# A change to a kernel

A Trainium2 kernel in raw Bass. Each change is traced through the code before it is run; then its result is given, and at the end why.

## The inputs

The reference program's inputs, by name, type and shape:

~~~text
x: float32 [8, 128, 256]
ctx_2048: float32 [8, 128, 256]
mask_BxS2_bk0: bool [8, 128]
L0_attn_Wq: float32 [256, 256]
L0_attn_bq: float32 [256]
L0_attn_Wk: float32 [256, 64]
L0_attn_bk: float32 [64]
L0_attn_Wv: float32 [256, 64]
L0_attn_bv: float32 [64]
L0_attn_Wo: float32 [64, 256]
L0_attn_bo: float32 [256]
L0_ffn_w_gate_up: float32 [1408, 256]
L0_ffn_w_down: float32 [256, 704]
~~~

## The kernel

This version passes the check below. Parts that the changes do not touch are left out, as marked.

~~~python
from contextlib import ExitStack
import numpy as np
import concourse.bass as bass
from concourse import mybir
F32 = mybir.dt.float32
F32R = mybir.dt.float32r
BF16 = mybir.dt.bfloat16
I16 = mybir.dt.int16
U8 = mybir.dt.uint8
ALU = mybir.AluOpType
ACT = mybir.ActivationFunctionType
AX = mybir.AxisListType
N_Q, N_KV = 16, 4
LN_EPS = 1e-5
QMAX = 127.0
Q_EPS = 1e-8
MASKED = -1e30
ATTENTION = (0, 1, 2, 3, 4)
FFN = (0, 1, 2, 3, 4, 5)
def rope_table(tokens, d):
    inv_freq = (1.0 / np.float32(10000.0) ** (np.arange(d // 2, dtype=np.float32) * np.float32(2.0) / np.float32(d)))
    emb = np.arange(tokens, dtype=np.float32)[:, None] * inv_freq.astype(np.float32)[None, :]
    cos, sin = np.cos(emb), np.sin(emb)
    return np.concatenate([cos, cos, -sin, sin], axis=1).astype(np.float32)
def decoder_layer(nc, x, ctx_in, mask, Wq, bq, Wk, bk, Wv, bv, Wo, bo, w_gu, w_down, rope, out):
    B, T, D = x.shape
    P = 128
    G = N_Q // N_KV
    H = N_KV
    DH = D // N_Q
    CKV = H * DH
    DC = D // P
    FF = w_down.shape[1]
    WT = 2 * FF // P
    FH = FF // 2
    FC = -(-FF // P)
    FL = FF - (FC - 1) * P
    QKV = 3 * CKV
    W1_FIRST = 4
    SELF_SCALE = 1.0 / float(np.sqrt(np.float32(DH)))
    CROSS_SCALE = 1.0 / float(np.sqrt(np.float32(D)))
    assert T == P and B % 2 == 0 and 2 * FF % P == 0 and FH <= 512 and WT == B + 3
    with ExitStack() as stack:
        def sb(name, shape, dt=F32):
            return stack.enter_context(nc.sbuf_tensor(name, shape, dt))
        ident = sb("ident", [P, P])
        ident_b = sb("ident_b", [P, P], BF16)
        causal = sb("causal", [P, H, T], BF16)
        ones = sb("ones", [P, P])
        ones_b = sb("ones_b", [3, P], BF16)
        exp_first = sb("exp_first", [1, 1])
        big_row = sb("big_row", [1, P], BF16)
        pow_exp = sb("pow_exp", [P, B])
        rope_sb = sb("rope_sb", [P, 4 * (DH // 2)])
        wq_raw = sb("wq_raw", [P, DC, D])
        wk_raw = sb("wk_raw", [P, DC, CKV])
        wqkv = sb("wqkv", [P, DC, QKV])
# ... lines 58 to 83 left out
        ln1_mv = sb("ln1_mv", [P, B, 2])
        ln1_var = sb("ln1_var", [P, B])
        ln1_negmean = sb("ln1_negmean", [P, B])
        ln1_affine = sb("ln1_affine", [P, B, 2])
        ln1_now = [sb(f"ln1_now{i}", [P, 2]) for i in range(2)]
        xn1 = [sb(f"xn1_{i}", [P, D]) for i in range(2)]
        xn1_T = sb("xn1_T", [P, DC, T])
        rot_cos = sb("rot_cos", [P, 2 * CKV])
        rot_sin = sb("rot_sin", [P, 2 * CKV])
        qk_rot = sb("qk_rot", [P, 2 * CKV])
        v_ones = [sb(f"v_ones{i}", [P, H, DH + 1]) for i in range(2)]
        head_block = sb("head_block", [CKV, H, T])
        qk_T = [sb(f"qk_T{i}", [CKV, 2, T]) for i in range(2)]
        k_block = [sb(f"k_block{i}", [CKV, H, T]) for i in range(2)]
        s_negmax = sb("s_negmax", [P, H])
        s_shifted = sb("s_shifted", [P, H, T])
        p_self = [sb(f"p_self{i}", [P, H, T]) for i in range(2)]
        p_self_T = sb("p_self_T", [P, H, T])
        y_rsum = sb("y_rsum", [P, H])
        y_aug = sb("y_aug", [P, CKV + 1])
        y_T = sb("y_T", [CKV + 1, T])
        x1_sum = sb("x1_sum", [P, 1])
        x1_negmean = [sb(f"x1_negmean{i}", [P, 1]) for i in range(2)]
# ... lines 107 to 139 left out
        h_amax = sb("h_amax", [P, 1])
        h_max_scaled = sb("h_max_scaled", [P, 1])
        h_scale = [sb(f"h_scale{i}", [P, 1]) for i in range(2)]
        h_scale_d = [sb(f"h_scale_d{i}", [P, 1]) for i in range(2)]
        h_inv = sb("h_inv", [P, 1])
        h_factor = [sb(f"h_factor{i}", [P, 1]) for i in range(2)]
        h_int = sb("h_int", [P, FF], I16)
        h_T = sb("h_T", [P, FC, T], BF16)
        ffn = [sb(f"ffn{i}", [P, D]) for i in range(2)]
        bank = [stack.enter_context(nc.psum_tensor(f"bank{i}", [P, 512], F32)) for i in range(8)]
        ps_lnw = bank[0]
        ps_qkv = bank[1]
        ps_c = bank[2]
        ps_s = bank[3]
        ps_p = bank[4]
        ps_y = bank[5]
        ps_xc = bank[6]
        ps_r = bank[7]
        YT0, YO0 = P, 2 * P
        ps_w2 = [bank[1], bank[3]]
        ps_w2_row = bank[4]
        ps_x = bank[0]
        ps_gate = [bank[1], bank[3]]
        ps_up = [bank[4], bank[5]]
        ps_h = bank[6]
        ps_d = bank[2]
        names = """waits_passed ident_zero ident_ready ident_b_ready causal_zero causal_ready const_ready pow_exp_ready
            wqkv_q wqkv_ready bias_q b_parts_ready excluded_ready any_valid_ready valid_psum valid_ready
            ln1_stats_done ln1_mv_done ln1_var_ready ln1_rstd_done ln1_ready exp_loaded b_step ln1_now_ready zeros_ready
            xn1_ready xn1_transposed xn1_T_ready qkv_done rot_cos_done rot_sin_done qk_ready v_ready
            qk_transposed qk_T_ready k_block_ready head_rows head_block_ready
            scores_done negmax_done shifted_ready p_ready p_transposed p_T_ready y_done y_rsum_done y_ready
            y_transposed y_T_ready attn_done x1_ready
            x1_negmean_done x1_sumsq_done ln2_var_done ln2_rstd_ready c_scale_ready xc_ready xc_transposed xc_T_ready
            cross_scores_done cross_negmax_done cross_bias_ready cross_p_ready cross_p_transposed cross_p_T_ready
            readout_done cross_rsum_done cross_factor_done x2_ready
            w1_amax_done w1_scale_done w1_inv_ready w1_int_ready w1_q_ready w1_transposed w1_hi_ready w1_lo_ready
            w2_amax_done w2_scale_done w2_inv_ready w2_int_ready w2_diag_ready w2_transposed w2_evacuated w2_T_ready
            w2_row_done w2_row_ready
            ln3_stats_done ln3_mv_done ln3_var_ready ln3_rstd_ready xn3_ready x_amax_done x_scale_done x_scale_h_ready x_inv_ready
            x_int_ready x_transposed x_T_ready gate_done up_done gate_ready up_ready hid_ready
# ... lines 181 to 183 left out
        s = {n: stack.enter_context(nc.semaphore(n)) for n in names}
        x_in_loaded = [stack.enter_context(nc.semaphore(f"x_in_loaded{i}")) for i in range(2)]
        ctx_loaded = [stack.enter_context(nc.semaphore(f"ctx_loaded{i}")) for i in range(2)]
        out_stored = [stack.enter_context(nc.semaphore(f"out_stored{i}")) for i in range(2)]
        def done(eng, name, j):
            eng.wait_ge(s[name], j + 1)
        def free(eng, name, j, back=1):
            if type(j) is int and j < back:
                return
            eng.wait_ge(s[name], j + 1 - back)
        def passed(eng):
            eng.sem_inc(s["waits_passed"], 1)
        def at(half, u, back):
            q = (u - back) // 2
            return 2 * half + (u - back), (u - back) % 2, half + q
        block = stack.enter_context(nc.Block())
        @block.sync
        def _(sp):
            def load_x(j, par):
                sp.dma_start(x_in[par][:, :], x[j]).then_inc(x_in_loaded[par], 16)
            def load_ctx(j, par):
                sp.dma_start(ctx_sb[par][:, :], ctx_in[j]).then_inc(ctx_loaded[par], 16)
            load_x(0, 0)
            sp.dma_start(b_raw[:, 0:D], bq.unsqueeze(0).to_broadcast([3, D])).then_inc(s["bias_loaded"], 16)
            sp.dma_start(b_raw[:, D:D + CKV], bk.unsqueeze(0).to_broadcast([3, CKV])).then_inc(s["bias_loaded"], 16)
            sp.dma_start(b_raw[:, D + CKV:D + 2 * CKV], bv.unsqueeze(0).to_broadcast([3, CKV])).then_inc(s["bias_loaded"], 16)
            sp.dma_start(wq_raw[:, :, :], Wq.rearrange("(c p) n -> p c n", p=P)).then_inc(s["wqkv_loaded"], 16)
            sp.dma_start(wk_raw[:, :, :], Wk.rearrange("(c p) n -> p c n", p=P)).then_inc(s["wqkv_loaded"], 16)
# ... lines 212 to 216 left out
            sp.dma_start(resid[:, :, :], x.rearrange("b t d -> t b d")).then_inc(s["resid_loaded"], 16)
            sp.dma_start(mask_row[:, :], mask.rearrange("b t -> (b t)").unsqueeze(0)).then_inc(s["mask_loaded"], 16)
            sp.dma_start(wo_aug[0:CKV, :], Wo).then_inc(s["wo_loaded"], 16)
            sp.dma_start(wo_aug[CKV:CKV + 1, :], bo.unsqueeze(0)).then_inc(s["wo_loaded"], 16)
            sp.dma_start(w1_raw[:, W1_FIRST:WT, :], w1_tiles[:, W1_FIRST:WT, :]).then_inc(s["w1_loaded"], 16)
            load_ctx(0, 0)
# ... lines 223 to 247 left out
        def _(pe):
            def transpose_xn1(half, u):
                k, par, n = at(half, u, 0)
                free(pe, "w1_lo_ready", 2 * k if type(k) is int and k < 3 else k + 3)
                done(pe, "xn1_ready", k)
                for c in range(DC):
                    last = nc.tensor.transpose(ps_lnw[:, c * T:(c + 1) * T], xn1[par][:, c * P:(c + 1) * P], ident[:, :])
                last.then_inc(s["xn1_transposed"], 1)
# ... lines 256 to 266 left out
                for c in range(DC):
                    last = nc.tensor.matmul(ps_qkv[:, 0:QKV], xn1_T[:, c, :], wqkv[:, c, :],
                                            start=False, stop=c == DC - 1)
                last.then_inc(s["qkv_done"], 1)
            def transpose_qk(half, u):
                k, _, _ = at(half, u, 0)
                done(pe, "qk_ready", k)
                passed(pe)
                for i in range(2):
                    last = nc.tensor.transpose(ps_qkv[0:CKV, D + i * T:D + (i + 1) * T],
                                               qk_rot[:, i * CKV:(i + 1) * CKV], ident[:, :])
                last.then_inc(s["qk_transposed"], 1)
            def self_scores(half, u):
                j, par, _ = at(half, u, 0)
                nc.tensor.matmul(ps_s[:, :], ident_b[:, :], causal[:, :, :], start=True, stop=False)
                done(pe, "k_block_ready", j)
                nc.tensor.matmul(ps_s[:, :], qk_T[par][:, 0, :], k_block[par][:, :, :],
                                 start=False, stop=True).then_inc(s["scores_done"], 1)
            def transpose_p(half, u):
                j, par, _ = at(half, u, 1)
                done(pe, "p_ready", j)
                for h in range(H):
                    last = nc.tensor.transpose(ps_p[:, h * T:(h + 1) * T], p_self[par][:, h, :], ident[:, :])
                last.then_inc(s["p_transposed"], 1)
            def weigh_values(half, u):
                j, par, _ = at(half, u, 1)
                done(pe, "p_T_ready", j)
                free(pe, "x1_ready", j)
                for h in range(H):
                    last = nc.tensor.matmul(ps_y[:, h * (DH + 1):(h + 1) * (DH + 1)], p_self_T[:, h, :],
                                            v_ones[par][:, h, :], start=True, stop=True)
                last.then_inc(s["y_done"], 1)
            def transpose_y(half, u):
                j, _, _ = at(half, u, 2)
                done(pe, "y_ready", j)
                nc.tensor.transpose(ps_y[0:CKV + 1, YT0:YT0 + T], y_aug[:, :], ident[:, :]).then_inc(s["y_transposed"], 1)
            def project_out(half, u):
                j, _, _ = at(half, u, 2)
                done(pe, "y_T_ready", j)
                nc.tensor.matmul(ps_y[:, YO0:YO0 + D], y_T[:, :], wo_aug[:, :],
                                 start=True, stop=True).then_inc(s["attn_done"], 1)
            def transpose_xc(half, u):
                j, par, n = at(half, u, 3)
                done(pe, "xc_ready", j)
                pe.wait_ge(ctx_loaded[par], 16 * (n + 1))
                for c in range(DC):
                    nc.tensor.transpose(ps_xc[:, c * T:(c + 1) * T], xc[par][:, c * P:(c + 1) * P], ident[:, :])
                for c in range(DC):
                    last = nc.tensor.transpose(ps_xc[:, D + c * T:D + (c + 1) * T],
                                               ctx_sb[par][:, c * P:(c + 1) * P], ident[:, :])
                last.then_inc(s["xc_transposed"], 1)
            def cross_scores(half, u):
                j, _, _ = at(half, u, 3)
                done(pe, "xc_T_ready", j)
                nc.tensor.matmul(ps_c[:, 0:T], big_row[0:1, :], excluded[0:1, bass.ds(j * T, T)], start=True, stop=False)
                for c in range(DC):
                    last = nc.tensor.matmul(ps_c[:, 0:T], xc_T[:, c, :], xc_T[:, DC + c, :],
                                            start=False, stop=c == DC - 1)
                last.then_inc(s["cross_scores_done"], 1)
            def transpose_cross_p(half, u):
                j, par, _ = at(half, u, 4)
                done(pe, "cross_p_ready", j)
                nc.tensor.transpose(ps_r[:, 0:T], p_cross[par][:, :], ident[:, :]).then_inc(s["cross_p_transposed"], 1)
            def readout(half, u):
                j, par, _ = at(half, u, 4)
                done(pe, "cross_p_T_ready", j)
                nc.tensor.matmul(ps_r[:, D:2 * D], p_cross_T[:, :], ctx_sb[par][:, :],
                                 start=True, stop=True).then_inc(s["readout_done"], 1)
            def attention_slot(half, u, stages=ATTENTION, tiles=()):
                if 2 in stages:
                    transpose_y(half, u)
                if 4 in stages:
                    transpose_cross_p(half, u)
                if 0 in stages:
                    transpose_xn1(half, u)
                if 2 in stages:
                    project_out(half, u)
                if 0 in stages:
                    project(half, u)
                if 3 in stages:
                    transpose_xc(half, u)
                if 1 in stages:
                    transpose_p(half, u)
                for o, par in tiles:
                    transpose_w1(o, par)
                if 0 in stages:
                    transpose_qk(half, u)
                if 4 in stages:
                    readout(half, u)
                if 3 in stages:
                    cross_scores(half, u)
                if 1 in stages:
                    weigh_values(half, u)
                if 0 in stages:
                    self_scores(half, u)
            def ps16(ps):
                return ps[:, :].bitcast(BF16)
# ... lines 364 to 367 left out
            pe.wait_ge(s["ident_b_ready"], 1)
            pe.wait_ge(s["causal_ready"], 1)
            attention_slot(0, 0, (0,), [(0, 0), (1, 1)])
            attention_slot(0, 1, (0, 1), [(2, 0), (3, 1)])
            pe.wait_ge(s["wo_loaded"], 32)
            attention_slot(1, 0, (0, 1, 2), [(4, 0), (5, 1)])
            pe.wait_ge(s["any_valid_ready"], 1)
            nc.tensor.matmul(ps_r[:, 0:B], ones[0:1, :], any_valid[0:1, :], start=True, stop=True).then_inc(s["valid_psum"], 1)
            pe.wait_ge(s["excluded_ready"], 1)
            attention_slot(1, 1, (0, 1, 2, 3), [(6, 0)])
# ... lines 378 to 391 left out
            nc.tensor.matmul(ps_w2_row[:, 0:D], ones[:, :], w2_diag[:, :, :],
                             start=True, stop=True).then_inc(s["w2_row_done"], 1)
            def transpose_x(half, u):
                k, par, _ = at(half, u, 0)
# ... lines 396 to 461 left out
        def _(act):
            def evacuate_xn1(half, u):
                k, _, _ = at(half, u, 0)
                done(act, "xn1_transposed", k)
                nc.scalar.copy(xn1_T[:, :, :], ps_lnw[:, 0:D].rearrange("p (c t) -> p c t", c=DC)).then_inc(s["xn1_T_ready"], 1)
            def upper_w1(o):
                done(act, "w1_transposed", o)
                nc.scalar.copy(w1_hi[:, :, bass.ds(o * P, P)],
                               ps_lnw[:, D:2 * D].rearrange("p (c t) -> p c t", c=DC)).then_inc(s["w1_hi_ready"], 1)
            def evacuate_qk(half, u):
                k, par, _ = at(half, u, 0)
                done(act, "qk_transposed", k)
                nc.scalar.copy(qk_T[par][:, :, :], ps_qkv[0:CKV, D:2 * D].rearrange("p (i t) -> p i t", i=2)).then_inc(s["qk_T_ready"], 1)
            def exp_self(half, u):
                j, par, _ = at(half, u, 1)
                done(act, "shifted_ready", j)
                nc.scalar.activation(p_self[par][:, :, :], s_shifted[:, :, :], ACT.Exp, scale=SELF_SCALE).then_inc(s["p_ready"], 1)
            def evacuate_p(half, u):
                j, _, _ = at(half, u, 1)
                done(act, "p_transposed", j)
                nc.scalar.copy(p_self_T[:, :, :], ps_p[:, :].rearrange("p (h t) -> p h t", h=H)).then_inc(s["p_T_ready"], 1)
            def evacuate_y(half, u):
                j, _, _ = at(half, u, 2)
                done(act, "y_transposed", j)
                nc.scalar.copy(y_T[:, :], ps_y[0:CKV + 1, YT0:YT0 + T]).then_inc(s["y_T_ready"], 1)
            def centre(half, u):
                j, par, _ = at(half, u, 2)
                done(act, "x1_negmean_done", j)
                nc.scalar.activation(xc[par][:, :], resid[:, j, :], ACT.Identity, bias=x1_negmean[par][:, 0:1]).then_inc(s["xc_ready"], 1)
            def square(half, u):
                j, par, _ = at(half, u, 2)
                nc.scalar.activation(x1_square[:, :], resid[:, j, :], ACT.Square, bias=x1_negmean[par][:, 0:1],
                                     accum_out=x1_sumsq[par][:, 0:1]).then_inc(s["x1_sumsq_done"], 1)
            def evacuate_xc(half, u):
                j, _, _ = at(half, u, 3)
                done(act, "xc_transposed", j)
                nc.scalar.copy(xc_T[:, :, :], ps_xc[:, :].rearrange("p (c t) -> p c t", c=2 * DC)).then_inc(s["xc_T_ready"], 1)
            def exp_cross(half, u):
                j, par, _ = at(half, u, 3)
                done(act, "cross_bias_ready", j)
                nc.scalar.activation(p_cross[par][:, :], ps_c[:, 0:T], ACT.Exp, bias=c_bias[:, 0:1], scale=c_scale[par][:, 0:1],
                                     accum_out=c_sum[par][:, 0:1]).then_inc(s["cross_p_ready"], 1)
            def evacuate_cross_p(half, u):
                j, _, _ = at(half, u, 4)
                done(act, "cross_p_transposed", j)
                nc.scalar.copy(p_cross_T[:, :], ps_r[:, 0:T]).then_inc(s["cross_p_T_ready"], 1)
            def quantise_w1(o, par):
                done(act, "w1_inv_ready", o)
                free(act, "w1_q_ready", o, 2)
                nc.scalar.mul(w1_int[par][:, :], w1_raw[:, o, :], w1_inv[par][:, 0:1]).then_inc(s["w1_int_ready"], 1)
            def attention_slot(half, u, stages=ATTENTION, tiles=()):
                if 2 in stages:
                    evacuate_y(half, u)
                if 4 in stages:
                    evacuate_cross_p(half, u)
                if 0 in stages:
                    evacuate_xn1(half, u)
                for o, par in tiles:
                    quantise_w1(o, par)
                if 1 in stages:
                    exp_self(half, u)
                if 3 in stages:
                    evacuate_xc(half, u)
                for o, par in tiles:
                    upper_w1(o)
                if 0 in stages:
                    evacuate_qk(half, u)
                if 1 in stages:
                    evacuate_p(half, u)
                if 2 in stages:
                    centre(half, u)
                    square(half, u)
                if 3 in stages:
                    exp_cross(half, u)
# ... lines 536 to 549 left out
            def quantise_h(half, u):
                j, par, _ = at(half, u, 3)
                free(act, "h_transposed", j)
                done(act, "h_factor_ready", j)
                nc.scalar.mul(h_int[:, :], hid[par][:, :], h_factor[par][:, 0:1]).then_inc(s["h_int_ready"], 1)
            def evacuate_x(half, u):
                j, _, _ = at(half, u, 1)
                free(act, "up_done", j)
                done(act, "x_transposed", j)
                nc.scalar.copy(x_int_T[:, :, :], ps_x[:, 0:D // 2].bitcast(I16).rearrange("p (c t) -> p c t", c=DC)).then_inc(s["x_T_ready"], 1)
            def silu_gate(half, u):
                j, par, _ = at(half, u, 1)
                done(act, "gate_done", j)
                for i in range(2):
                    last = nc.scalar.activation(gate[par][:, i, :], ps_gate[i][:, 0:FH], ACT.Silu, scale=x_scale[par][:, 0:1])
                last.then_inc(s["gate_ready"], 1)
            def evacuate_up(half, u):
                j, par, _ = at(half, u, 1)
                done(act, "up_done", j)
                for i in range(2):
                    last = nc.scalar.copy(up[par][:, i, :], ps_up[i][:, 0:FH])
                last.then_inc(s["up_ready"], 1)
            def quantise_x(half, u):
                j, par, _ = at(half, u, 0)
                done(act, "x_inv_ready", j)
                nc.scalar.mul(x_int[par][:, :], xn3[par][:, :], x_inv[par][:, 0:1]).then_inc(s["x_int_ready"], 1)
# ... lines 576 to 602 left out
        @block.vector
        def _(dve):
            def broadcast(ap, n):
                return ap.unsqueeze(2).to_broadcast([ap.shape[0], ap.shape[1], n])
            nc.vector.memset(ones[:, :], 1.0).then_inc(s["const_ready"], 1)
            nc.vector.memset(ones_b[:, :], 1.0).then_inc(s["const_ready"], 1)
            nc.vector.memset(big_row[:, :], -MASKED).then_inc(s["const_ready"], 1)
            nc.vector.memset(pow_exp[:, :], -0.5).then_inc(s["pow_exp_ready"], 1)
            nc.vector.memset(y_aug[:, :], 1.0)
            for i in range(2):
                last = nc.vector.memset(v_ones[i][:, :, :], 1.0)
            last.then_inc(s["zeros_ready"], 1)
            def stats_1(first, n, count):
                dve.wait_ge(s["ln1_stats_done"], n)
                for j in range(first, n):
                    last = nc.vector.bn_aggr(ln1_mv[:, j, :], ln1_stats[:, j, :])
                last.then_inc(s["ln1_mv_done"], 1)
                dve.wait_ge(s["ln1_mv_done"], count)
                nc.vector.tensor_scalar(ln1_negmean[:, first:n], ln1_mv[:, first:n, 0], -1.0, None, ALU.mult)
                nc.vector.tensor_scalar(ln1_var[:, first:n], ln1_mv[:, first:n, 1], LN_EPS, None, ALU.add).then_inc(s["ln1_var_ready"], 1)
            dve.wait_ge(x_in_loaded[0], 16)
            nc.vector.bn_stats(ln1_stats[:, 0, :], x_in[0][:, :]).then_inc(s["ln1_stats_done"], 1)
            stats_1(0, 1, 1)
            dve.wait_ge(s["ident_ready"], 1)
            nc.vector.tensor_copy(ident_b[:, :], ident[:, :]).then_inc(s["ident_b_ready"], 1)
            dve.wait_ge(s["bias_loaded"], 48)
            for h in range(H):
# ... lines 630 to 637 left out
            for i in range(2):
# ... lines 639 to 641 left out
                nc.vector.tensor_tensor(rests[i + 1][:, :], rests[i][:, :], b_upper[:, :], ALU.subtract).then_inc(s["b_step"], 1)
            nc.vector.tensor_scalar(b_sum[:, :], b_qkv[:, :], ident[0:3, 0:1], None, ALU.mult).then_inc(s["b_step"], 1)
            dve.wait_ge(s["b_step"], 6)
            nc.vector.scalar_tensor_tensor(b_sum[:, :], b_rest[0][:, :], ident[0:3, 1:2], b_sum[:, :], ALU.mult, ALU.add).then_inc(s["b_step"], 1)
            dve.wait_ge(s["b_step"], 7)
            nc.vector.scalar_tensor_tensor(b_parts[:, :], b_rest[1][:, :], ident[0:3, 2:3], b_sum[:, :],
                                           ALU.mult, ALU.add).then_inc(s["b_parts_ready"], 1)
            dve.wait_ge(s["wqkv_loaded"], 48)
            for c in range(DC):
# ... lines 651 to 657 left out
            last.then_inc(s["wqkv_ready"], 1)
            dve.wait_ge(x_in_loaded[1], 16)
            nc.vector.bn_stats(ln1_stats[:, 1, :], x_in[1][:, :]).then_inc(s["ln1_stats_done"], 1)
            stats_1(1, 2, 2)
            cos_hf = rope_sb[:, 0:DH].unsqueeze(1).to_broadcast([P, 2 * H, DH])
            sin_thf = rope_sb[:, DH:2 * DH].rearrange("p (t f) -> p t f", t=2)
            heads = ps_qkv[:, 0:2 * CKV].rearrange("p (h d) -> p h d", d=DH)
            swapped = ps_qkv[:, 0:2 * CKV].rearrange("p (h t f) -> p t h f", t=2, f=DH // 2)
            rs = rot_sin[:, :].rearrange("p (h t f) -> p t h f", t=2, f=DH // 2)
            def rotate_parts(half, u):
                k, par, _ = at(half, u, 0)
                done(dve, "qkv_done", k)
                nc.vector.tensor_tensor(rot_cos[:, :].rearrange("p (h d) -> p h d", d=DH), heads, cos_hf,
                                        ALU.mult).then_inc(s["rot_cos_done"], 1)
                for t in range(2):
                    last = nc.vector.tensor_tensor(rs[:, t], swapped[:, 1 - t],
                                                   sin_thf[:, t].unsqueeze(1).to_broadcast([P, 2 * H, DH // 2]), ALU.mult)
                last.then_inc(s["rot_sin_done"], 1)
                nc.vector.tensor_copy(v_ones[par][:, :, 0:DH],
                                      ps_qkv[:, 2 * CKV:QKV].rearrange("p (h d) -> p h d", h=H)).then_inc(s["v_ready"], 1)
            def rotate_sum(half, u):
                k, _, _ = at(half, u, 0)
                done(dve, "rot_sin_done", k)
                nc.vector.tensor_tensor(qk_rot[:, :], rot_cos[:, :], rot_sin[:, :], ALU.add).then_inc(s["qk_ready"], 1)
            scores = ps_s[:, :].rearrange("p (h t) -> p h t", h=H)
            def max_scores(half, u):
                j, _, _ = at(half, u, 1)
                done(dve, "scores_done", j)
                nc.vector.tensor_reduce(s_negmax[:, :], scores, AX.X, ALU.max, negate=True).then_inc(s["negmax_done"], 1)
            def shift_scores(half, u):
                j, _, _ = at(half, u, 1)
                done(dve, "negmax_done", j)
                free(dve, "p_ready", j)
                nc.vector.tensor_tensor(s_shifted[:, :, :], scores, broadcast(s_negmax[:, :], T), ALU.add).then_inc(s["shifted_ready"], 1)
            def invert_sum(half, u):
                j, _, _ = at(half, u, 1)
                y = ps_y[:, 0:H * (DH + 1)].rearrange("p (h e) -> p h e", h=H)
                done(dve, "y_done", j)
                nc.vector.reciprocal(y_rsum[:, :], y[:, :, DH]).then_inc(s["y_rsum_done"], 1)
            def normalise_y(half, u):
                j, _, _ = at(half, u, 1)
                y = ps_y[:, 0:H * (DH + 1)].rearrange("p (h e) -> p h e", h=H)
                done(dve, "y_rsum_done", j)
                nc.vector.tensor_tensor(y_aug[:, 0:CKV].rearrange("p (h d) -> p h d", h=H), y[:, :, 0:DH],
                                        broadcast(y_rsum[:, :], DH), ALU.mult).then_inc(s["y_ready"], 1)
            def residual_1(half, u):
                j, par, _ = at(half, u, 2)
                done(dve, "attn_done", j)
                nc.vector.scalar_tensor_tensor(resid[:, j, :], ps_y[:, YO0:YO0 + D], 1.0, resid[:, j, :], ALU.mult, ALU.add,
                                               accum_out=x1_sum[:, 0:1]).then_inc(s["x1_ready"], 1)
            def mean_1(half, u):
                j, par, _ = at(half, u, 2)
                done(dve, "x1_ready", j)
                nc.vector.tensor_scalar(x1_negmean[par][:, :], x1_sum[:, :], -1.0 / D, None, ALU.mult).then_inc(s["x1_negmean_done"], 1)
            def scale_cross(half, u):
                j, par, _ = at(half, u, 3)
                done(dve, "ln2_rstd_ready", j)
                nc.vector.tensor_scalar(c_scale[par][:, :], ln2_rstd[par][:, :], CROSS_SCALE, None, ALU.mult).then_inc(s["c_scale_ready"], 1)
            def max_cross(half, u):
                j, _, _ = at(half, u, 3)
                done(dve, "cross_scores_done", j)
                nc.vector.tensor_reduce(c_negmax[:, :], ps_c[:, 0:T], AX.X, ALU.max, negate=True).then_inc(s["cross_negmax_done"], 1)
            def bias_cross(half, u):
                j, par, _ = at(half, u, 3)
                done(dve, "cross_negmax_done", j)
                nc.vector.tensor_scalar(c_bias[:, :], c_negmax[:, :], c_scale[par][:, 0:1], None, ALU.mult).then_inc(s["cross_bias_ready"], 1)
            def invert_cross_sum(half, u):
                j, par, _ = at(half, u, 4)
                done(dve, "cross_p_ready", j)
                nc.vector.reciprocal(c_rsum[:, :], c_sum[par][:, :]).then_inc(s["cross_rsum_done"], 1)
            def factor_cross(half, u):
                j, _, _ = at(half, u, 4)
                done(dve, "cross_rsum_done", j)
                nc.vector.tensor_tensor(c_factor[:, :], c_rsum[:, :], valid[:, bass.ds(j, 1)], ALU.mult).then_inc(s["cross_factor_done"], 1)
            def residual_2(half, u):
                j, _, _ = at(half, u, 4)
                done(dve, "cross_factor_done", j)
                done(dve, "readout_done", j)
                nc.vector.scalar_tensor_tensor(resid[:, j, :], ps_r[:, D:2 * D], c_factor[:, 0:1], resid[:, j, :],
                                               ALU.mult, ALU.add).then_inc(s["x2_ready"], 1)
            def amax_w1(o, par):
                nc.vector.tensor_reduce(w1_amax[par][:, :], w1_raw[:, o, :], AX.X, ALU.max,
                                        apply_absolute_value=True).then_inc(s["w1_amax_done"], 1)
            def scale_w1(o, par):
                done(dve, "w1_amax_done", o)
                free(dve, "w1_q_ready", o, 2)
                nc.vector.tensor_scalar(w1_scale[par][:, :], w1_amax[par][:, :], 1.0 / QMAX, Q_EPS, ALU.mult, ALU.max).then_inc(s["w1_scale_done"], 1)
            def invert_w1(o, par):
                done(dve, "w1_scale_done", o)
                nc.vector.reciprocal(w1_inv[par][:, :], w1_scale[par][:, :]).then_inc(s["w1_inv_ready"], 1)
            def lower_w1(o):
                done(dve, "w1_hi_ready", o)
                nc.vector.tensor_tensor(w1_lo[:, :, bass.ds(o * P, P)], ps_lnw[:, D:2 * D].rearrange("p (c t) -> p c t", c=DC),
                                        w1_hi[:, :, bass.ds(o * P, P)].bitcast(F32), ALU.subtract).then_inc(s["w1_lo_ready"], 1)
            def attention_slot(half, u, stages=ATTENTION, tiles=()):
                for o, par in tiles:
                    amax_w1(o, par)
                for o, par in tiles:
                    scale_w1(o, par)
                for o, par in tiles:
                    invert_w1(o, par)
                if 1 in stages:
                    max_scores(half, u)
                    shift_scores(half, u)
                if 0 in stages:
                    rotate_parts(half, u)
                    rotate_sum(half, u)
                if 2 in stages:
                    residual_1(half, u)
                    mean_1(half, u)
                for o, par in tiles:
                    lower_w1(o)
                if 4 in stages:
                    invert_cross_sum(half, u)
                    factor_cross(half, u)
                    residual_2(half, u)
                if 3 in stages:
                    scale_cross(half, u)
                    max_cross(half, u)
                    bias_cross(half, u)
                if 1 in stages:
                    invert_sum(half, u)
                    normalise_y(half, u)
# ... lines 781 to 822 left out
            def stats_3(half, u):
                k, _, _ = at(half, u, 0)
                nc.vector.bn_stats(ln3_stats[:, :], resid[:, k, :]).then_inc(s["ln3_stats_done"], 1)
            def mean_var_3(half, u):
                k, _, _ = at(half, u, 0)
                done(dve, "ln3_stats_done", k)
                passed(dve)
                nc.vector.bn_aggr(ln3_mv[:, :], ln3_stats[:, :]).then_inc(s["ln3_mv_done"], 1)
            def var_eps_3(half, u):
                k, par, _ = at(half, u, 0)
                done(dve, "ln3_mv_done", k)
                nc.vector.tensor_scalar(ln3_var[par][:, :], ln3_mv[:, 1:2], LN_EPS, None, ALU.add).then_inc(s["ln3_var_ready"], 1)
# ... lines 835 to 841 left out
            def keep_x_scale(half, u):
                j, par, _ = at(half, u, 2)
                done(dve, "x_scale_done", j)
                nc.vector.tensor_copy(x_scale_h[par][:, :], x_scale[par][:, :]).then_inc(s["x_scale_h_ready"], 1)
            def scale_x(half, u):
                k, par, _ = at(half, u, 0)
                done(dve, "x_amax_done", k)
                free(dve, "gate_ready", k, 2)
                nc.vector.tensor_scalar(x_scale[par][:, :], x_amax[:, :], 1.0 / QMAX, Q_EPS, ALU.mult, ALU.max).then_inc(s["x_scale_done"], 1)
            def invert_x_scale(half, u):
                k, par, _ = at(half, u, 0)
                done(dve, "x_scale_done", k)
                nc.vector.reciprocal(x_inv[par][:, :], x_scale[par][:, :]).then_inc(s["x_inv_ready"], 1)
            def scale_h(half, u):
# ... lines 856 to 861 left out
                done(dve, "h_max_done", j)
                nc.vector.tensor_scalar(h_scale[par][:, :], h_max_scaled[:, :], 1.0 / QMAX, Q_EPS, ALU.mult, ALU.max).then_inc(s["h_scale_done"], 1)
            def invert_h_scale(half, u):
                j, par, _ = at(half, u, 3)
                done(dve, "h_scale_done", j)
                nc.vector.reciprocal(h_inv[:, :], h_scale[par][:, :]).then_inc(s["h_inv_done"], 1)
            def factor_h(half, u):
                j, par, _ = at(half, u, 3)
                done(dve, "h_inv_done", j)
                nc.vector.tensor_tensor(h_factor[par][:, :], h_inv[:, :], x_scale_h[par][:, :], ALU.mult).then_inc(s["h_factor_ready"], 1)
            def evacuate_h(half, u):
                j, par, _ = at(half, u, 4)
# ... lines 874 to 880 left out
            def scale_down(half, u):
# ... lines 882 to 885 left out
                nc.vector.scalar_tensor_tensor(ffn[par][:, :], ps_d[:, 0:D], h_scale_d[par][:, 0:1], w2_scale_row[:, :],
                                               ALU.mult, ALU.mult).then_inc(s["ffn_ready"], 1)
            def ffn_slot(half, u, stages=FFN):
                if 0 in stages:
# ... lines 890 to 909 left out
                if 2 in stages:
                    scale_h(half, u)
            dve.wait_ge(s["x2_ready"], 4)
            ffn_slot(0, 0, (0,))
            attention_slot(B // 2 + 1, 0, (3, 4))
# ... lines 915 to 928 left out
        @block.gpsimd
        def _(pool):
            nc.gpsimd.memset(ident[:, :], 0.0).then_inc(s["ident_zero"], 1)
            pool.wait_ge(s["ident_zero"], 1)
            nc.gpsimd.affine_select(out=ident[:, :], in_=ident[:, :], compare_op=ALU.not_equal, fill=1.0, base=0,
                                    pattern=[[-1, P]], channel_multiplier=1).then_inc(s["ident_ready"], 1)
            nc.gpsimd.memset(causal[:, :, :], 0.0).then_inc(s["causal_zero"], 1)
            pool.wait_ge(s["causal_zero"], 1)
            nc.gpsimd.affine_select(out=causal[:, :, :], in_=causal[:, :, :], compare_op=ALU.is_ge, fill=MASKED, base=0,
                                    pattern=[[0, H], [-1, T]], channel_multiplier=1).then_inc(s["causal_ready"], 1)
            nc.gpsimd.memset(head_block[:, :, :], 1.0).then_inc(s["head_rows"], 1)
            pool.wait_ge(s["head_rows"], 1)
            nc.gpsimd.affine_select(out=head_block[:, :, :], in_=head_block[:, :, :], compare_op=ALU.is_ge, fill=0.0,
                                    base=0, pattern=[[-DH, H], [0, T]], channel_multiplier=1).then_inc(s["head_rows"], 1)
            pool.wait_ge(s["head_rows"], 2)
            nc.gpsimd.affine_select(out=head_block[:, :, :], in_=head_block[:, :, :], compare_op=ALU.is_ge, fill=0.0,
                                    base=DH - 1, pattern=[[DH, H], [0, T]], channel_multiplier=-1).then_inc(s["head_block_ready"], 1)
            def rstd_1(first, n, count):
                pool.wait_ge(s["ln1_var_ready"], count)
                nc.gpsimd.tensor_tensor(ln1_affine[:, first:n, 0], ln1_var[:, first:n], pow_exp[:, first:n], ALU.pow).then_inc(s["ln1_rstd_done"], 1)
                pool.wait_ge(s["ln1_rstd_done"], count)
                nc.gpsimd.tensor_tensor(ln1_affine[:, first:n, 1], ln1_negmean[:, first:n], ln1_affine[:, first:n, 0], ALU.mult).then_inc(s["ln1_ready"], 1)
                pool.wait_ge(s["ln1_ready"], count)
            def norm_1(half, u):
                k, par, n = at(half, u, 0)
                nc.gpsimd.tensor_copy(ln1_now[par][:, :], ln1_affine[:, k, :]).then_inc(s["ln1_now_ready"], 1)
                done(pool, "ln1_now_ready", k)
                pool.wait_ge(x_in_loaded[par], 16 * (n + 1))
                passed(pool)
                nc.gpsimd.tensor_scalar(xn1[par][:, :], x_in[par][:, :], ln1_now[par][:, 0:1], ln1_now[par][:, 1:2],
                                        ALU.mult, ALU.add).then_inc(s["xn1_ready"], 1)
            def block_keys(half, u):
                k, par, _ = at(half, u, 0)
                done(pool, "qk_T_ready", k)
                nc.gpsimd.tensor_tensor(k_block[par][:, :, :], qk_T[par][:, 1, :].unsqueeze(1).to_broadcast([CKV, H, T]),
                                        head_block[:, :, :], ALU.mult).then_inc(s["k_block_ready"], 1)
            def rstd_2(half, u):
                j, par, _ = at(half, u, 3)
                done(pool, "x1_sumsq_done", j)
                passed(pool)
                nc.gpsimd.tensor_scalar(ln2_var[par][:, :], x1_sumsq[par][:, :], 1.0 / D, LN_EPS, ALU.mult, ALU.add).then_inc(s["ln2_var_done"], 1)
                done(pool, "ln2_var_done", j)
                nc.gpsimd.tensor_tensor(ln2_rstd[par][:, :], ln2_var[par][:, :], pow_exp[:, 0:1], ALU.pow).then_inc(s["ln2_rstd_ready"], 1)
            def rescale_w1(o, par):
                done(pool, "w1_int_ready", o)
                free(pool, "w1_transposed", o, 2)
                passed(pool)
                nc.gpsimd.tensor_scalar(w1_q[par][:, :], w1_int[par][:, :], w1_scale[par][:, 0:1], 1.0,
                                        ALU.mult, ALU.mult).then_inc(s["w1_q_ready"], 1)
            def attention_slot(half, u, stages=ATTENTION, tiles=()):
                if 0 in stages:
                    norm_1(half, u)
                if 3 in stages:
                    rstd_2(half, u)
                for o, par in tiles:
                    rescale_w1(o, par)
                if 0 in stages:
                    block_keys(half, u)
            pool.wait_ge(s["pow_exp_ready"], 1)
            rstd_1(0, 1, 1)
            pool.wait_ge(s["head_block_ready"], 1)
            attention_slot(0, 0, (0,), [(0, 0), (1, 1)])
            rstd_1(1, 2, 2)
            attention_slot(0, 1, (0, 1), [(2, 0), (3, 1)])
            rstd_1(2, B, 3)
            attention_slot(1, 0, (0, 1, 2), [(4, 0), (5, 1)])
            attention_slot(1, 1, (0, 1, 2, 3), [(6, 0)])
            with pool.Fori(2, B // 2) as half:
                for u in (0, 1):
                    attention_slot(half, u, tiles=[(2 * half + u + 3, 1 - u)])
            attention_slot(B // 2, 0, (1, 2, 3, 4))
            attention_slot(B // 2, 1, (2, 3, 4))
            def rstd_3(half, u):
                k, par, _ = at(half, u, 0)
                done(pool, "ln3_var_ready", k)
                nc.gpsimd.tensor_tensor(ln3_rstd[par][:, :], ln3_var[par][:, :], pow_exp[:, 0:1], ALU.pow).then_inc(s["ln3_rstd_ready"], 1)
            def hidden(half, u):
                j, par, _ = at(half, u, 2)
                done(pool, "up_ready", j)
                free(pool, "h_int_ready", j, 2)
                nc.gpsimd.tensor_tensor(hid[par][:, :].rearrange("p (i f) -> p i f", i=2), gate[par][:, :, :], up[par][:, :, :],
                                        ALU.mult).then_inc(s["hid_ready"], 1)
            def add_residual(half, u):
                j, par, n = at(half, u, 5)
                done(pool, "ffn_ready", j)
                nc.gpsimd.tensor_tensor(resid[:, j, :], ffn[par][:, :], resid[:, j, :], ALU.add).then_inc(s["y_out_ready"], 1)
            def ffn_slot(half, u, stages=FFN):
                if 0 in stages:
# ... lines 1017 to 1037 left out
_INS = ["x", "ctx_2048", "mask_BxS2_bk0", "L0_attn_Wq", "L0_attn_bq", "L0_attn_Wk", "L0_attn_bk", "L0_attn_Wv",
        "L0_attn_bv", "L0_attn_Wo", "L0_attn_bo", "L0_ffn_w_gate_up", "L0_ffn_w_down"]
def kernel(**inputs):
# ... lines 1041 to 1046 left out
    for name in _INS:
        a = _np.ascontiguousarray(inputs[name])
        arrays[f"in_{name}"] = a
        args.append(nc.dram_tensor(f"in_{name}", a.shape, _mybir.dt.from_np(a.dtype), kind="ExternalInput").ap())
    B, T, D = inputs["x"].shape
    a = rope_table(T, D // N_Q)
    arrays["rope"] = a
    args.append(nc.dram_tensor("rope", a.shape, _mybir.dt.from_np(a.dtype), kind="ExternalInput").ap())
    args.append(nc.dram_tensor("out_x", (B, T, D), _mybir.dt.float32, kind="ExternalOutput").ap())
# ... lines 1056 to 1058 left out
~~~

## The check

Each version is built for the chip and then run in the instruction-level simulator with its race detector on. The run must end, and the outputs must be finite and agree with the reference within bounds. A version can fail by a data race, a semaphore race, a deadlock, NaN or inf, wrong values, a read of memory that it has not written, or a refusal by the build. The simulator fills memory that was never written with NaN and refuses most reads of bytes that still belong to an earlier tile.

## Change 1, to the kernel above

~~~diff
--- before.py
+++ after.py
@@ -36,6 +36,7 @@
     FC = -(-FF // P)
     FL = FF - (FC - 1) * P
     QKV = 3 * CKV
+    HP = P // H
     W1_FIRST = 4
     SELF_SCALE = 1.0 / float(np.sqrt(np.float32(DH)))
     CROSS_SCALE = 1.0 / float(np.sqrt(np.float32(D)))
@@ -45,7 +46,7 @@
             return stack.enter_context(nc.sbuf_tensor(name, shape, dt))
         ident = sb("ident", [P, P])
         ident_b = sb("ident_b", [P, P], BF16)
-        causal = sb("causal", [P, H, T], BF16)
+        causal = sb("causal", [P, 2, T], BF16)
         ones = sb("ones", [P, P])
         ones_b = sb("ones_b", [3, P], BF16)
         exp_first = sb("exp_first", [1, 1])
@@ -90,11 +91,9 @@
         xn1_T = sb("xn1_T", [P, DC, T])
         rot_cos = sb("rot_cos", [P, 2 * CKV])
         rot_sin = sb("rot_sin", [P, 2 * CKV])
-        qk_rot = sb("qk_rot", [P, 2 * CKV])
+        qk_rot = sb("qk_rot", [P, 2, H, HP])
         v_ones = [sb(f"v_ones{i}", [P, H, DH + 1]) for i in range(2)]
-        head_block = sb("head_block", [CKV, H, T])
-        qk_T = [sb(f"qk_T{i}", [CKV, 2, T]) for i in range(2)]
-        k_block = [sb(f"k_block{i}", [CKV, H, T]) for i in range(2)]
+        qk_T = [sb(f"qk_T{i}", [P, 2, T]) for i in range(2)]
         s_negmax = sb("s_negmax", [P, H])
         s_shifted = sb("s_shifted", [P, H, T])
         p_self = [sb(f"p_self{i}", [P, H, T]) for i in range(2)]
@@ -146,29 +145,29 @@
         h_int = sb("h_int", [P, FF], I16)
         h_T = sb("h_T", [P, FC, T], BF16)
         ffn = [sb(f"ffn{i}", [P, D]) for i in range(2)]
-        bank = [stack.enter_context(nc.psum_tensor(f"bank{i}", [P, 512], F32)) for i in range(8)]
+        ps_s = stack.enter_context(nc.psum_tensor("ps_s", [P, 2, 512], F32))
+        bank = [stack.enter_context(nc.psum_tensor(f"bank{i}", [P, 512], F32)) for i in range(6)]
         ps_lnw = bank[0]
         ps_qkv = bank[1]
-        ps_c = bank[2]
-        ps_s = bank[3]
-        ps_p = bank[4]
-        ps_y = bank[5]
-        ps_xc = bank[6]
-        ps_r = bank[7]
+        ps_p = bank[2]
+        ps_y = bank[3]
+        ps_xc = bank[4]
+        ps_r = bank[5]
+        ps_c = ps_r[:, T:2 * T]
         YT0, YO0 = P, 2 * P
-        ps_w2 = [bank[1], bank[3]]
-        ps_w2_row = bank[4]
+        ps_w2 = [ps_s[:, 0], ps_s[:, 1]]
+        ps_w2_row = bank[2]
         ps_x = bank[0]
-        ps_gate = [bank[1], bank[3]]
-        ps_up = [bank[4], bank[5]]
-        ps_h = bank[6]
-        ps_d = bank[2]
+        ps_gate = [ps_s[:, 0], ps_s[:, 1]]
+        ps_up = [bank[1], bank[2]]
+        ps_h = bank[4]
+        ps_d = bank[3]
         names = """waits_passed ident_zero ident_ready ident_b_ready causal_zero causal_ready const_ready pow_exp_ready
             wqkv_q wqkv_ready bias_q b_parts_ready excluded_ready any_valid_ready valid_psum valid_ready
             ln1_stats_done ln1_mv_done ln1_var_ready ln1_rstd_done ln1_ready exp_loaded b_step ln1_now_ready zeros_ready
             xn1_ready xn1_transposed xn1_T_ready qkv_done rot_cos_done rot_sin_done qk_ready v_ready
-            qk_transposed qk_T_ready k_block_ready head_rows head_block_ready
-            scores_done negmax_done shifted_ready p_ready p_transposed p_T_ready y_done y_rsum_done y_ready
+            qk_transposed qk_T_ready
+            head_scored scores_done negmax_done shifted_ready p_ready p_transposed p_T_ready y_done y_rsum_done y_ready
             y_transposed y_T_ready attn_done x1_ready
             x1_negmean_done x1_sumsq_done ln2_var_done ln2_rstd_ready c_scale_ready xc_ready xc_transposed xc_T_ready
             cross_scores_done cross_negmax_done cross_bias_ready cross_p_ready cross_p_transposed cross_p_T_ready
@@ -273,15 +272,21 @@
                 done(pe, "qk_ready", k)
                 passed(pe)
                 for i in range(2):
-                    last = nc.tensor.transpose(ps_qkv[0:CKV, D + i * T:D + (i + 1) * T],
-                                               qk_rot[:, i * CKV:(i + 1) * CKV], ident[:, :])
+                    last = nc.tensor.transpose(ps_qkv[:, D + i * T:D + (i + 1) * T],
+                                               qk_rot[:, i], ident[:, :])
                 last.then_inc(s["qk_transposed"], 1)
             def self_scores(half, u):
                 j, par, _ = at(half, u, 0)
-                nc.tensor.matmul(ps_s[:, :], ident_b[:, :], causal[:, :, :], start=True, stop=False)
-                done(pe, "k_block_ready", j)
-                nc.tensor.matmul(ps_s[:, :], qk_T[par][:, 0, :], k_block[par][:, :, :],
-                                 start=False, stop=True).then_inc(s["scores_done"], 1)
+                for b in range(2):
+                    nc.tensor.matmul(ps_s[:, b, 0:2 * T], ident_b[:, :], causal[:, :, :], start=True, stop=False)
+                done(pe, "qk_T_ready", j)
+                for n, h in enumerate((0, 2, 1, 3)):
+                    if n >= 2:
+                        pe.wait_ge(s["head_scored"], 2 * j + n - 1)
+                    rows = slice(h * HP, h * HP + DH)
+                    last = nc.tensor.matmul(ps_s[:, h // 2, (h % 2) * T:(h % 2 + 1) * T], qk_T[par][rows, 0, :],
+                                            qk_T[par][rows, 1, :], start=False, stop=n >= 2)
+                    last.then_inc(s["head_scored" if n < 2 else "scores_done"], 1)
             def transpose_p(half, u):
                 j, par, _ = at(half, u, 1)
                 done(pe, "p_ready", j)
@@ -471,7 +476,7 @@
             def evacuate_qk(half, u):
                 k, par, _ = at(half, u, 0)
                 done(act, "qk_transposed", k)
-                nc.scalar.copy(qk_T[par][:, :, :], ps_qkv[0:CKV, D:2 * D].rearrange("p (i t) -> p i t", i=2)).then_inc(s["qk_T_ready"], 1)
+                nc.scalar.copy(qk_T[par][:, :, :], ps_qkv[:, D:2 * D].rearrange("p (i t) -> p i t", i=2)).then_inc(s["qk_T_ready"], 1)
             def exp_self(half, u):
                 j, par, _ = at(half, u, 1)
                 done(act, "shifted_ready", j)
@@ -609,6 +614,7 @@
             nc.vector.memset(big_row[:, :], -MASKED).then_inc(s["const_ready"], 1)
             nc.vector.memset(pow_exp[:, :], -0.5).then_inc(s["pow_exp_ready"], 1)
             nc.vector.memset(y_aug[:, :], 1.0)
+            nc.vector.memset(qk_rot[:, :, :, :], 0.0)
             for i in range(2):
                 last = nc.vector.memset(v_ones[i][:, :, :], 1.0)
             last.then_inc(s["zeros_ready"], 1)
@@ -664,6 +670,8 @@
             heads = ps_qkv[:, 0:2 * CKV].rearrange("p (h d) -> p h d", d=DH)
             swapped = ps_qkv[:, 0:2 * CKV].rearrange("p (h t f) -> p t h f", t=2, f=DH // 2)
             rs = rot_sin[:, :].rearrange("p (h t f) -> p t h f", t=2, f=DH // 2)
+            def by_head(rot):
+                return rot[:, :].rearrange("p (i h d) -> p i h d", i=2, h=H)
             def rotate_parts(half, u):
                 k, par, _ = at(half, u, 0)
                 done(dve, "qkv_done", k)
@@ -678,17 +686,19 @@
             def rotate_sum(half, u):
                 k, _, _ = at(half, u, 0)
                 done(dve, "rot_sin_done", k)
-                nc.vector.tensor_tensor(qk_rot[:, :], rot_cos[:, :], rot_sin[:, :], ALU.add).then_inc(s["qk_ready"], 1)
-            scores = ps_s[:, :].rearrange("p (h t) -> p h t", h=H)
+                nc.vector.tensor_tensor(qk_rot[:, :, :, 0:DH], by_head(rot_cos), by_head(rot_sin), ALU.add).then_inc(s["qk_ready"], 1)
+            scores = ps_s[:, :, 0:2 * T].rearrange("p b (h t) -> p b h t", h=2)
+            def by_bank(ap):
+                return ap.rearrange("p (b h) t -> p b h t", b=2)
             def max_scores(half, u):
                 j, _, _ = at(half, u, 1)
-                done(dve, "scores_done", j)
-                nc.vector.tensor_reduce(s_negmax[:, :], scores, AX.X, ALU.max, negate=True).then_inc(s["negmax_done"], 1)
+                dve.wait_ge(s["scores_done"], 2 * j + 2)
+                nc.vector.tensor_reduce(s_negmax[:, :].rearrange("p (b h) -> p b h", b=2), scores, AX.X, ALU.max, negate=True).then_inc(s["negmax_done"], 1)
             def shift_scores(half, u):
                 j, _, _ = at(half, u, 1)
                 done(dve, "negmax_done", j)
                 free(dve, "p_ready", j)
-                nc.vector.tensor_tensor(s_shifted[:, :, :], scores, broadcast(s_negmax[:, :], T), ALU.add).then_inc(s["shifted_ready"], 1)
+                nc.vector.tensor_tensor(by_bank(s_shifted[:, :, :]), scores, by_bank(broadcast(s_negmax[:, :], T)), ALU.add).then_inc(s["shifted_ready"], 1)
             def invert_sum(half, u):
                 j, _, _ = at(half, u, 1)
                 y = ps_y[:, 0:H * (DH + 1)].rearrange("p (h e) -> p h e", h=H)
@@ -935,14 +945,7 @@
             nc.gpsimd.memset(causal[:, :, :], 0.0).then_inc(s["causal_zero"], 1)
             pool.wait_ge(s["causal_zero"], 1)
             nc.gpsimd.affine_select(out=causal[:, :, :], in_=causal[:, :, :], compare_op=ALU.is_ge, fill=MASKED, base=0,
-                                    pattern=[[0, H], [-1, T]], channel_multiplier=1).then_inc(s["causal_ready"], 1)
-            nc.gpsimd.memset(head_block[:, :, :], 1.0).then_inc(s["head_rows"], 1)
-            pool.wait_ge(s["head_rows"], 1)
-            nc.gpsimd.affine_select(out=head_block[:, :, :], in_=head_block[:, :, :], compare_op=ALU.is_ge, fill=0.0,
-                                    base=0, pattern=[[-DH, H], [0, T]], channel_multiplier=1).then_inc(s["head_rows"], 1)
-            pool.wait_ge(s["head_rows"], 2)
-            nc.gpsimd.affine_select(out=head_block[:, :, :], in_=head_block[:, :, :], compare_op=ALU.is_ge, fill=0.0,
-                                    base=DH - 1, pattern=[[DH, H], [0, T]], channel_multiplier=-1).then_inc(s["head_block_ready"], 1)
+                                    pattern=[[0, 2], [-1, T]], channel_multiplier=1).then_inc(s["causal_ready"], 1)
             def rstd_1(first, n, count):
                 pool.wait_ge(s["ln1_var_ready"], count)
                 nc.gpsimd.tensor_tensor(ln1_affine[:, first:n, 0], ln1_var[:, first:n], pow_exp[:, first:n], ALU.pow).then_inc(s["ln1_rstd_done"], 1)
@@ -957,11 +960,6 @@
                 passed(pool)
                 nc.gpsimd.tensor_scalar(xn1[par][:, :], x_in[par][:, :], ln1_now[par][:, 0:1], ln1_now[par][:, 1:2],
                                         ALU.mult, ALU.add).then_inc(s["xn1_ready"], 1)
-            def block_keys(half, u):
-                k, par, _ = at(half, u, 0)
-                done(pool, "qk_T_ready", k)
-                nc.gpsimd.tensor_tensor(k_block[par][:, :, :], qk_T[par][:, 1, :].unsqueeze(1).to_broadcast([CKV, H, T]),
-                                        head_block[:, :, :], ALU.mult).then_inc(s["k_block_ready"], 1)
             def rstd_2(half, u):
                 j, par, _ = at(half, u, 3)
                 done(pool, "x1_sumsq_done", j)
@@ -982,11 +980,8 @@
                     rstd_2(half, u)
                 for o, par in tiles:
                     rescale_w1(o, par)
-                if 0 in stages:
-                    block_keys(half, u)
             pool.wait_ge(s["pow_exp_ready"], 1)
             rstd_1(0, 1, 1)
-            pool.wait_ge(s["head_block_ready"], 1)
             attention_slot(0, 0, (0,), [(0, 0), (1, 1)])
             rstd_1(1, 2, 2)
             attention_slot(0, 1, (0, 1), [(2, 0), (3, 1)])
~~~

### Trace

**Step 1. Hunks in order.**
- `HP = P // H` is added: 128 // 4 = 32.
- `causal` goes from [P, H, T] to [P, 2, T].
- `qk_rot` becomes [P, 2, H, HP], `qk_T` becomes 128 partitions tall, and `head_block` and `k_block` go.
- PSUM: `ps_s` is one two-bank tensor and `bank` has six entries. `ps_c` becomes `ps_r[:, T:2 * T]`, and the FFN aliases move.
- Names: `k_block_ready`, `head_rows` and `head_block_ready` go; `head_scored` comes.
- PE: `transpose_qk` writes all partitions; `self_scores` does two mask matmuls and four head matmuls.
- ACT: `evacuate_qk` copies 128 partitions.
- DVE: memset of `qk_rot`, strided `rotate_sum`, two-bank `scores`, and a wait on `scores_done` of 2j+2.
- Pool: the `causal` pattern shrinks; the `head_block` set-up and `block_keys` go.

**Step 2. Sizes.** `ps_lnw[:, D:2 * D]` fills a 512-column bank, so D = 256, DH = 16, CKV = 64, QKV = 192, DC = 2. PSUM takes 2 + 6 = 8 banks, which fits. SBUF shrinks in `causal`, `head_block` and `k_block`; `qk_rot` grows from 512 to 1024 bytes per partition. No space question remains.

**Step 3. Is the padding of `qk_rot` written?** `rotate_sum` writes only `[:, :, :, 0:DH]`, 16 of every 32 columns. The transposes read all 128 columns of `qk_rot[:, i]`. `nc.vector.memset(qk_rot[:, :, :, :], 0.0)` writes the rest early on the same DVE queue, and many DVE instructions with waits lie between it and the first `qk_ready`. PE waits `done(pe, "qk_ready", k)`. No NaN arises here.

**Step 4. Are the head matmuls legal and in order?** Rows are 0:16, 32:48, 64:80 and 96:112, and the start partitions 0/32/64/96 are legal row tiles. The Trainium skill's TensorE page says matmuls complete in program order, but its PSUM page warns that different row tiles must not write one bank at once. The order is h = 0 (bank 0), 2 (bank 1), 1 (bank 0), 3 (bank 1). For n = 2 the wait is `head_scored` ≥ 2j+1, and for n = 3 it is ≥ 2j+2. At j = 0 these are 1 and 2; at j = 5, 11 and 12. Two increments come per j, from h = 0 and then h = 2. So h = 1 starts after h = 0 has left its bank, and likewise h = 3 after h = 2. All increments come from one in-order engine before the waits that need them. No hang follows.

**Step 5. Accumulation.** Each mask matmul has `start=True` over 256 columns of its own bank, clearing that bank and setting those columns. The four heads add into 128-column halves with `start=False`. The `stop` value has no hardware effect. Both banks hold mask plus scores. `scores_done` rises twice per j, and `dve.wait_ge(s["scores_done"], 2 * j + 2)` is met only by both.

**Step 6. Reuse of `ps_s`.** The mask matmul for j follows `weigh_values(j-1)` on PE, which waits `p_T_ready`. That follows `exp_self`, `shifted_ready` and so both DVE reads of j-1. Closed. For `qk_T`, `evacuate_qk(k)` follows PE's `transpose_qk(k)`, which is later on PE than `self_scores(k-2)`. Closed without `block_keys`.

**Step 7. DVE shapes.** `scores` is [P, 2, 2, 128] with bank step 512; the reduce output is [P, 2, 2]. `by_bank(s_shifted)` and the broadcast match it. `tensor_tensor` takes one PSUM input. `by_head` gives [P, 2, 4, 16] on both sides. These have at most three free dimensions.

**Step 8. `ps_c` inside bank 5.** Bank 5 now carries `ps_r[:, 0:T]` (transposed cross P), columns 128:256 (cross scores) and 256:512 (readout). In the earlier kernel cross scores had a bank of their own. Take a middle slot with stage 4 at j = 4 and stage 3 at j = 5. PE's order is:
- `transpose_cross_p(4)`, waiting `cross_p_ready` ≥ 5;
- `transpose_xc(5)`;
- `readout(4)`, waiting `cross_p_T_ready` ≥ 5 and incrementing `readout_done` to 5;
- `cross_scores(5)`, waiting only `done(pe, "xc_T_ready", j)`, that is ≥ 6.

Is everything off bank 5 when `transpose_cross_p(4)` writes? `exp_cross(4)` has incremented `cross_p_ready`, and `max_cross(4)` preceded `cross_bias_ready`. `residual_2(3)` stands before `max_cross(4)` on DVE. Yes. `readout(4)` also follows ACT's copy through `cross_p_T_ready`. Yes.

**Step 9. Is DVE off bank 5 when `cross_scores(5)` writes?** `residual_2(4)` does `done(dve, "readout_done", j)` and then reads `ps_r[:, D:2 * D]`, bank 5, on all partitions. It can begin only after `readout(4)`, the very instruction preceding `cross_scores(5)` on PE. Its completion raises `x2_ready`, which `cross_scores` does not wait for.

Could `xc_T_ready` carry that order? It comes from ACT's `evacuate_xc(5)`, which waits `xc_transposed`, incremented by PE before `readout(4)`. Of the three ACT functions that can stand between `evacuate_cross_p` and it (`evacuate_xn1`, `quantise_w1`, `exp_self`), this slot has only `exp_self`, which waits on `shifted_ready`. In DVE's slot that comes before `residual_2(4)`. So `xc_T_ready` can reach 6 with `residual_2(4)` not yet started, and usually does.

Nothing between `readout` and `cross_scores` in the PE slot adds a wait, and both functions are printed whole and unchanged. The mask matmul with `big_row` writes columns 128:256 of bank 5 while DVE may be reading columns 256:512 of the same bank in all four quadrants. The Trainium skill's PSUM page says TensorE write against VectorE read in one bank × quadrant collides even at disjoint columns. No program order helps across engines.

**Step 10. First occurrence.** In slot (1, 1) stage 4 is absent, so no readout precedes `cross_scores(0)`. The loop's first trip, half = 2, u = 0, has stage 4 with j = 0 and stage 3 with j = 1. There `readout(0)` and `cross_scores(1)` are adjacent, and the pair repeats in every slot of the loop.

**Step 11. Other places.** The `cross_scores` group's `start=True` clears bank 5's bits, but no group spans it, so values are not lost that way. The reader of `valid_psum` in `ps_r[:, 0:B]` is left out. The FFN bank aliases depend on left-out `gate_up`, `down` and `transpose_x` lines, and are not judged.

**Step 12. Weighing.** Row tiles, padding, counts and shapes close. The unordered pair `cross_scores(j)` write and `residual_2(j-1)` read on bank 5 stays open on every schedule and is met at half = 2. The forecast is a data race in the form of a PSUM bank conflict.

Verdict before the run: it fails with a data race (chance of passing: 8 in 100).

### Result

The version failed with a data race.

~~~text
PsumBankConflict: PSUM bank conflict (core 0): DVE READ(bank5) and the earlier PE WRITE(bank5) both use PSUM bank 7, partitions 0-31, and nothing orders them: the earlier instruction is PE instruction #124 and engine DVE is only synchronized with PE instructions through #123.
Prior Instruction I-405 :  PE Matmult out=[dt.float32@bank5_set+128:[[512, 128], [1, 128]]] in=[dt.bfloat16@excluded_set:R[PE_tmp_403][[1024, 1], [1, 128]], dt.bfloat16@big_row_set:[[128, 1], [1, 128]]] start_tensor_calc=True stop_tensor_calc=False tile_size=(32, 128) tile_position=(0, 0) 
Current Instruction I-1528 : DVE TensorScalarPtr out=[dt.float32@resid_set:R[DVE_tmp_1526][[2048, 128], [1, 256]]] in=[dt.float32@bank5_set+256:[[512, 128], [1, 256]], dt.float32@c_factor_set:[[1, 128], [1, 1]], dt.float32@resid_set:R[DVE_tmp_1526][[2048, 128], [1, 256]]] op0=AluOpType.mult reverse0=False op1=AluOpType.add reverse1=False apply_transpose=False is_tensor_scalar_addr=False is_scalar_tensor_tensor=True is_tensor_tensor_scan=False negate_second_output=False  update:S[x2_ready]++1
~~~

## Trying a fix

Step 9 found it. Bank 5's PE WRITE, I-405 at column 128 (PE #124), is the `big_row` matmul of `cross_scores`; DVE's READ, I-1528 at column 256, is `residual_2`. DVE is synchronized only through #123. The write must wait for the previous batch's `x2_ready`.

~~~diff
--- before.py
+++ after.py
@@ -324,4 +324,5 @@
                 j, _, _ = at(half, u, 3)
                 done(pe, "xc_T_ready", j)
+                free(pe, "x2_ready", j)
                 nc.tensor.matmul(ps_c[:, 0:T], big_row[0:1, :], excluded[0:1, bass.ds(j * T, T)], start=True, stop=False)
                 for c in range(DC):
~~~

`cross_scores(j)` now waits for `x2_ready` ≥ j, raised by `residual_2(j-1)`; j = 0 skips it. DVE reaches that read on results that PE issues earlier in the slot, including `readout` and the w1 transposes, so no cycle appears in printed slots. The next increment waits for `readout(j)`, later on PE, so the count is safe. Left-out tail slots and the moved FFN banks could still hide a fault, but likely do not. Chance of passing: 85 in 100.

The patched version passed the check.

The pass confirms that the order from `residual_2` to the next batch's `cross_scores` was what the check lacked. The patch cures the fault and keeps the row-tiled scores and the shared bank. It gives up the overlap of that DVE read with the cross-score matmuls. The try's remarks on the tail slots and the moved FFN banks were guesses at left-out lines; the check found no fault there. The patched version was not run on a chip.

## Why change 1 failed

The PSUM page of the Trainium skill sets the rule by bank × quadrant, TensorE write against VectorE read included, so disjoint columns do not help. Before the change `ps_c` was `bank[2]` and `ps_r` was `bank[7]`, which kept the two accesses apart with no wait. By that page a chip would raise `PSUM_COLLISION` and could return wrong data if they overlap.

The trace in hindsight. The forecast was right. Steps 8 to 10 decided it, and they hold: the shared bank, the adjacent `readout` and `cross_scores`, and a wait on `xc_T_ready` alone.

Step 9's "in all four quadrants" holds, though the message names only partitions 0-31: the matmul's output and DVE's PSUM input each cover 128 partitions. Step 9's "usually does" is a guess at timing that the run does not measure. Step 12's "on every schedule" describes the missing order, not an overlap in time.

Step 11 left open the reader of `valid_psum` and the FFN bank aliases. The patched version changes neither and passes, which settles them for the check, while the left-out lines remain unseen.

To carry over. When a change moves a result into a PSUM bank that another result uses, check that any two accesses by different engines to the same bank and 32-partition quadrant are ordered, directly or through other waits, disjoint columns and reads against reads included.
